# A change to a kernel

A Trainium2 kernel in raw Bass. Each change is traced through the code before it is run; then its result is given, and at the end why.

## The inputs

From the reference program:

~~~python
kernel_name = 'mk_decoder_preln_d1_seqx_r4_2af991'
~~~

The reference program's inputs, by name, type and shape:

~~~text
x: float32 [4, 512, 512]
ctx_2048: float32 [4, 64, 512]
L0_attn_Wq: float32 [2048, 512]
L0_attn_Wk: float32 [2048, 512]
L0_attn_Wv: float32 [2048, 512]
L0_attn_Wa: float32 [16, 512]
L0_attn_Wb: float32 [16, 512]
L0_attn_Wg: float32 [2048, 512]
L0_attn_Wo: float32 [512, 2048]
L0_attn_cw_q: float32 [2048, 4]
L0_attn_cb_q: float32 [2048]
L0_attn_cw_k: float32 [2048, 4]
L0_attn_cb_k: float32 [2048]
L0_attn_cw_v: float32 [2048, 4]
L0_attn_cb_v: float32 [2048]
L0_attn_A_log: float32 [16]
L0_attn_dt_bias: float32 [16]
L0_attn_norm_w: float32 [2048]
L0_xattn_Wq: float32 [512, 512]
L0_xattn_bq: float32 [512]
L0_xattn_Wkv: float32 [512, 1024]
L0_xattn_bkv: float32 [1024]
L0_xattn_Wp: float32 [512, 512]
L0_xattn_bp: float32 [512]
L0_ffn_ln1_w: float32 [512]
L0_ffn_ln2_w: float32 [512]
L0_ffn_wq: float32 [512, 2048]
L0_ffn_wk: float32 [512, 512]
L0_ffn_wv: float32 [512, 512]
L0_ffn_wo: float32 [2048, 512]
L0_ffn_qnorm_w: float32 [2048]
L0_ffn_knorm_w: float32 [512]
L0_ffn_router_w: float32 [512, 8]
L0_ffn_router_bias: float32 [8]
L0_ffn_wg: float32 [8, 512, 256]
L0_ffn_wu: float32 [8, 512, 256]
L0_ffn_wd: float32 [8, 256, 512]
~~~

## The kernel

This version passes the check below. Parts that the changes do not touch are left out, as marked.

~~~python
from contextlib import ExitStack
import concourse.bass as bass
from concourse import mybir
ALU = mybir.AluOpType
ACT = mybir.ActivationFunctionType
AX = mybir.AxisListType
F32 = mybir.dt.float32
F32R = mybir.dt.float32r
BF16 = mybir.dt.bfloat16
P = 128
B, SEQ, DIM = 4, 512, 512
TOK = B * SEQ
TILES = TOK // P
KT = DIM // P
CH = SEQ // P
# ... lines 16 to 37 left out
    def sem(name):
        held.append(nc.alloc_semaphore(f"{prefix}_{name}"))
        return held[-1]
    ctx.callback(release)
    return sem
P_LG, P_BETA, P_NBD, P_G, P_END = 16, 32, 48, 64, 80
# ... lines 44 to 47 left out
def front(nc, x_dram, ctx_dram, X, A, const_dram, parts, ptab, wo, wraw, kf, vi, vs, rows_dram):
    with ExitStack() as ctx:
        sem = semaphores(nc, ctx, "fr")
        def sb(n, s, d=F32):
            return ctx.enter_context(nc.sbuf_tensor(f"fr_{n}", s, d))
# ... lines 53 to 57 left out
        xt = sb("xt", [P, 2, CH, DIM])
# ... lines 59 to 74 left out
        sums = sb("sums", [P, HEADS, TILES])
        rows = sb("rows", [P, 2, P])
# ... lines 77 to 102 left out
        summed, sums_turned, rows_ready, rows_out = sem("summed"), sem("sums_turned"), sem("rows_ready"), sem("rows_out")
# ... lines 104 to 252 left out
        def _(dve):
            n = [0]
            def then(ins):
                n[0] += 1
                ins.then_inc(step, 1)
                dve.wait_ge(step, n[0])
# ... lines 259 to 309 left out
            flat = "p b c h -> p (b c) h"
# ... lines 311 to 353 left out
SB = 16
BK = B * (P // SB)
# ... lines 356 to 359 left out
def delta_heads(nc, xn_parts, A, const_dram, ptab, wo, wraw, osq, og_dram, lo_dram, images_dram, rows_dram):
    with ExitStack() as ctx:
        sem = semaphores(nc, ctx, "gd")
        def sb(n, s, d=F32):
            return ctx.enter_context(nc.sbuf_tensor(f"gd_{n}", s, d))
        cst = sb("cst", [P, 3 * P])
        ident, later, levels = cst[:, 0:P], cst[:, P:2 * P], cst[:, 2 * P:3 * P]
# ... lines 367 to 397 left out
        R = sb("R", [P, B, P])
        U = sb("U", [P, B, P])
        S = sb("S", [P, B, P])
# ... lines 401 to 406 left out
        blank = sb("blank", [BK, SB, SB])
# ... lines 408 to 840 left out
        def _(act):
# ... lines 842 to 851 left out
            def slot(i, c, back, has1, has2, has3, more):
                n = i * CH + c
                par, parm = c % 2, (c + 1) % 2
                h2, h1 = (i if c < 2 else i + 1), (i if c < 3 else i + 1)
# ... lines 856 to 932 left out
        def _(pool):
# ... lines 934 to 947 left out
            def solve(m):
# ... lines 949 to 951 left out
                for j in range(1, STEPS):
                    rows = slice(j + 1, SB)
# ... lines 954 to 961 left out
            def slot(i, c, back, has1, has2, has3, more):
                n = i * CH + c
                par, parm = c % 2, (c + 1) % 2
                h2, c2 = (i if c < 2 else i + 1), (c + 2) % CH
                h1, c1 = (i if c < 3 else i + 1), (c + 1) % CH
                h3, c3 = (i if c < 1 else i + 1), (c + 3) % CH
                if has3:
# ... lines 969 to 974 left out
                    sums = ptab[:, bass.ds(h3, 1), P_LG + c3 * B:P_LG + c3 * B + B].rearrange("p o n -> p (o n)")
# ... lines 976 to 1037 left out
def delta_out(nc, A, X, x_dram, const_dram, osq, wo, kf, vi, vs, wp, kbd, vq, bqb, bpb, xres, rstd, mean, og_dram):
    with ExitStack() as ctx:
        sem = semaphores(nc, ctx, "go")
        def sb(n, s, d=F32):
            return ctx.enter_context(nc.sbuf_tensor(f"go_{n}", s, d))
# ... lines 1043 to 1080 left out
        def _(sp):
            def load(t, s):
                sp.dma_start(ogt[:, s], og_tiles[:, :, bass.ds(t * P, P)]).then_inc(tile_in[s], 16)
            sp.dma_start(ident[:, :], const_dram[:, C_ID:C_ID + P]).then_inc(cst_in, 16)
            load(0, 0)
            load(1, 1)
            for b in range(B):
                sp.dma_start(xres[:, b * CH:(b + 1) * CH, :], x_dram[b * SEQ:(b + 1) * SEQ, :].rearrange("(t p) d -> p t d", p=P)).then_inc(x_in, 16)
# ... lines 1089 to 1099 left out
        def _(pool):
# ... lines 1101 to 1105 left out
            for j in range(GH):
                rows = slice(j * XD, (j + 1) * XD)
                nc.gpsimd.tensor_copy(kbd[rows, 0, :, j * KEYS:(j + 1) * KEYS], kT[rows, :, :]).then_inc(part_ready, 1)
            pool.wait_ge(part_ready, GH)
            for j in range(GH):
                rows = slice(j * XD, (j + 1) * XD)
                nc.gpsimd.tensor_tensor(kbd[rows, 1, :, j * KEYS:(j + 1) * KEYS], kT[rows, :, :],
                                        kbd[rows, 0, :, j * KEYS:(j + 1) * KEYS].bitcast(F32), ALU.subtract).then_inc(part_ready, 1)
# ... lines 1114 to 1183 left out
        def _(dve):
            def rests(t, s):
                for q in range(HQ):
                    hs = slice(q * QH, (q + 1) * QH)
                    dve.wait_ge(lead, t * HQ + q + 1)
                    nc.vector.tensor_tensor(og_parts[1][:, s, hs, :], ogt[:, s, hs, :], og_parts[0][:, s, hs, :].bitcast(F32),
                                            ALU.subtract).then_inc(rest, 1)
# ... lines 1191 to 1200 left out
            for q in range(HQ):
                if q == 2:
                    rests(0, 0)
                for n in pieces(q):
                    dve.wait_ge(w_lead, n + 1)
                    nc.vector.tensor_tensor(wo_parts[1][piece(n)], psW[n % 3][:, :].rearrange("p (h n) -> p h n", h=QH),
                                            wo_parts[0][piece(n)].bitcast(F32), ALU.subtract).then_inc(copied, 1)
# ... lines 1208 to 1212 left out
            def slot(t, i, s, nxt):
# ... lines 1214 to 1220 left out
                nc.vector.bn_stats(stats[:, bass.ds(t, 1), :].rearrange("p o s -> p (o s)"), x_t).then_inc(stat_done, 1)
# ... lines 1222 to 1229 left out
def stage_attn(nc, I, const_dram, wo, kf, vi, vs, osq, og_dram, lo_dram, images_dram, rows_dram):
    A = {k[len("L0_attn_"):]: v for k, v in I.items() if k.startswith("L0_attn_")}
    X = {k[len("L0_xattn_"):]: v for k, v in I.items() if k.startswith("L0_xattn_")}
    with ExitStack() as ctx:
        parts = [ctx.enter_context(nc.sbuf_tensor(f"xn_{n}", [P, KT, TOK], F32R)) for n in ("lead", "rest")]
        ptab = ctx.enter_context(nc.sbuf_tensor("ptab", [P, HEADS, PW], F32))
# ... lines 1236 to 1238 left out
XH, XD = 16, 32
XS_STEP = 8 * TOK // TILES
XS_ROWS = 8 * TOK + P
ROW = DIM + 16
AT_ID, AT_FIRST, AT_SHARE = DIM, DIM + 1, DIM + 2
# ... lines 1244 to 1249 left out
def cross_tiles(nc, X, const_dram, xres, rstd, mean, wp, kbd, vq, bqb, bpb, ahead, xs_dram, out_dram):
    with ExitStack() as ctx:
        sem = semaphores(nc, ctx, "xt")
        def sb(n, s, d=F32):
            return ctx.enter_context(nc.sbuf_tensor(f"xt_{n}", s, d))
# ... lines 1255 to 1257 left out
        xt = sb("xt", [P, 2, DIM])
# ... lines 1259 to 1272 left out
        sums = sb("sums", [P, 2, XH])
# ... lines 1274 to 1277 left out
        blank = sb("blank", [P, ROW])
# ... lines 1279 to 1285 left out
        blank_set, blank_out = sem("blank_set"), sem("blank_out")
        wq_in = sem("wq_in")
        ident_in, ident_ready, out_done = sem("ident_in"), sem("identb"), [sem("out0"), sem("out1")]
# ... lines 1289 to 1296 left out
        def tiles(eng, slot):
            last = TILES - 1
            slot(0, 0, 0, last)
# ... lines 1300 to 1302 left out
            for t in range(TILES - 3, TILES):
                slot(t, t // 2, t % 2, last - t)
# ... lines 1305 to 1307 left out
        def _(sp):
            sp.dma_start(ident[:, :], const_dram[:, C_ID:C_ID + P]).then_inc(ident_in, 16)
# ... lines 1310 to 1312 left out
            def slot(t, i, s, left):
                sp.dma_start(xs_dram[bass.ds(t * XS_STEP, XS_STEP), :].rearrange("(j p) d -> p j d", p=P),
                             blank[:, :].unsqueeze(1).to_broadcast([P, XS_STEP // P, ROW])).then_inc(blank_out, 16)
                sp.wait_ge(y_ready, t + 2)
                sp.dma_start(out_dram[bass.ds(t * P, P), :], y[:, s, :]).then_inc(out_done[s], 16)
            sp.wait_ge(blank_set, 2)
            sp.dma_start(xs_dram[XS_ROWS - P:XS_ROWS, :], blank[:, :]).then_inc(blank_out, 16)
# ... lines 1320 to 1323 left out
            for s in range(2):
                sp.wait_ge(out_done[s], 16 + 8 * TILES)
        @block.gpsimd
        def _(pool):
            def fetch(t, par):
                nc.gpsimd.tensor_tensor(xt[:, par, :], xres[:, bass.ds(t, 1), :].rearrange("p o d -> p (o d)"), bpb[:, :], ALU.add).then_inc(bias_ready, 1)
            def slot(t, i, s, left):
                if left > 0:
                    pool.wait_ge(y_ready, t + 1)
# ... lines 1333 to 1339 stand in the diff
        @block.tensor
        def _(pe):
            def turn_x(t):
                pe.wait_ge(xn_ready, t + 1)
                for k in range(KT):
# ... lines 1345 to 1498 left out
        def _(dve):
            def normalise(t):
# ... lines 1501 to 1503 left out
                nc.vector.tensor_copy(st[:, 1:2], rstd[:, bass.ds(t, 1)]).then_inc(st_ready, 1)
                dve.wait_ge(st_ready, t + 1)
                nc.vector.tensor_scalar(xn[:, :], xres[:, bass.ds(t, 1), :].rearrange("p o d -> p (o d)"), st[:, 0:1], st[:, 1:2],
                                        ALU.subtract, ALU.mult).then_inc(xn_ready, 1)
# ... lines 1508 to 1512 left out
            def quantise(t, par):
# ... lines 1514 to 1522 left out
                nc.vector.tensor_scalar(qi[:, :], qf[:].rearrange("p h d -> p (h d)"), MAGIC, None, ALU.subtract).then_inc(qi_ready, 1)
# ... lines 1524 to 1531 left out
            def integers(t, g):
                dve.wait_ge(exp_done, t * GR + g + 1)
                nc.vector.tensor_scalar(Pi[:, g % 2, :], E[:, g % 2].rearrange("p h n -> p (h n)"), MAGIC, MAGIC,
                                        ALU.add, ALU.subtract).then_inc(p_ready, 1)
# ... lines 1536 to 1542 left out
            def add(t, i, s):
                dve.wait_ge(y_sum, t + 1)
                dve.wait_ge(bias_ready, t + 1)
                dve.wait_ge(out_done[s], i * 16 + 16)
                nc.vector.tensor_tensor(y[:, s, :], psQ[:, :], xt[:, s, :], ALU.add).then_inc(y_ready, 1)
            def slot(t, i, s, left):
# ... lines 1549 to 1567 left out
                nc.vector.reciprocal(rec[:, :], sums[:, s, :]).then_inc(rec_ready, 1)
# ... lines 1569 to 1575 left out
            for s in range(2):
                dve.sem_inc(out_done[s], 16)
# ... lines 1578 to 1597 left out
EXPERTS, INNER = 8, 256
# ... lines 1599 to 1604 left out
def self_project(nc, F, x_dram, const_dram, rope_dram, weights, xn_dram, qk_dram, v_dram, qk_last):
    with ExitStack() as ctx:
        sem = semaphores(nc, ctx, "sp")
        def sb(n, s, d=F32):
            return ctx.enter_context(nc.sbuf_tensor(f"sp_{n}", s, d))
# ... lines 1610 to 1617 left out
        xt = sb("xt", [P, 2, DIM])
# ... lines 1619 to 1632 left out
        spare = wq[:, :, :].rearrange("p k n -> p (k n)")
# ... lines 1634 to 1661 left out
        def _(sp):
            def rows(dram, b, c):
                return dram[bass.ds(b * SEQ + c * P, P), :]
            def load(b, c):
                sp.dma_start(xt[:, c % 2, :], rows(x_dram, b, c)).then_inc(x_in[c % 2], 16)
# ... lines 1667 to 1670 left out
            def slot(t, b, c, head, left):
                s = c % 2
                if left > 0:
                    sp.wait_ge(xn_done, t + 2)
                    sp.dma_start(rows(xn_dram, b, c + 1), xn[:, 1 - s, :]).then_inc(xn_out[1 - s], 16)
# ... lines 1676 to 1681 left out
                sp.dma_start(rows(v_dram, b, c), vt[:, s, :]).then_inc(v_out[s], 16)
            load(0, 0)
            sp.dma_start(ident[:, :], const_dram[:, C_ID:C_ID + P]).then_inc(ident_in, 16)
            sp.dma_start(ln1[:, :], F["ln1_w"].rearrange("(k p) -> p k", p=P), allow_slow_non_contiguous=True).then_inc(ln_in, 16)
            load(0, 1)
            sp.dma_start(qnw[:, :], F["qnorm_w"].partition_broadcast(P)).then_inc(cst_in, 16)
            sp.dma_start(knw[:, :], F["knorm_w"].partition_broadcast(P)).then_inc(cst_in, 16)
            sp.dma_start(rope[:, :, :, :], rope_dram.rearrange("(t p) a n -> p t a n", p=P)).then_inc(cst_in, 16)
            sp.wait_ge(xn_done, 1)
            sp.dma_start(xn_dram[0:P, :], xn[:, 0, :]).then_inc(xn_out[0], 16)
# ... lines 1692 to 1832 left out
        def _(pool):
            def rest_h(t, s):
                pool.wait_ge(h_lead, t + 1)
                nc.gpsimd.tensor_tensor(h_parts[1][:, s], hT[:, :, :], h_parts[0][:, s].bitcast(F32), ALU.subtract).then_inc(h_rest, 1)
# ... lines 1837 to 1853 left out
            nc.gpsimd.tensor_tensor(w_parts[1][:, :, 0, :], raw(0), w_parts[0][:, :, 0, :].bitcast(F32), ALU.subtract).then_inc(w_first, 1)
# ... lines 1855 to 1858 left out
        def _(dve):
            def spreads(t, s):
                dve.wait_ge(x_in[s], (t - s) * 8 + 16)
                nc.vector.bn_stats(bns[:, :], xt[:, s, :]).then_inc(bn_done, 1)
                dve.wait_ge(bn_done, t + 1)
            def norms(t, s):
# ... lines 1865 to 1868 left out
                nc.vector.tensor_scalar(xn[:, s, :], xt[:, s, :], mv[:, 0:1], st[:, 0:1], ALU.subtract, ALU.mult).then_inc(xn_done, 1)
# ... lines 1870 to 1884 left out
            def slot(t, b, c, head, left):
# ... lines 1886 to 1902 left out
                flat = qk[s].rearrange("p h d -> p (h d)")
                for j in range(QN):
                    nc.vector.scalar_tensor_tensor(out=flat[:, j * DIM:(j + 1) * DIM], in0=Bk[j][:, :], scalar=rq[:, 0:1],
# ... lines 1906 to 1909 left out
                nc.vector.scalar_tensor_tensor(out=flat[:, QN * DIM:RT * DIM], in0=Bk[4][:, :], scalar=rq[:, 1:2],
# ... lines 1911 to 1923 left out
            def rest_w(j):
                dve.wait_ge(w_lead, j + 1)
                nc.vector.tensor_tensor(w_parts[1][:, :, j, :], raw(j), w_parts[0][:, :, j, :].bitcast(F32), ALU.subtract).then_inc(w_next, 1)
# ... lines 1927 to 1930 left out
            nc.vector.tensor_tensor(h_parts[1][:, 0], hT[:, :, :], h_parts[0][:, 0].bitcast(F32), ALU.subtract).then_inc(h_rest, 1)
# ... lines 1932 to 1937 left out
class Route:
    def __init__(self, nc, ctx):
        def sb(n, s, d=F32):
            return ctx.enter_context(nc.sbuf_tensor(f"ro_{n}", s, d))
        I32 = mybir.dt.int32
        self.ident, self.upper, self.ones = sb("ident", [P, P]), sb("upper", [P, P]), sb("ones", [P, P])
        self.x1 = sb("x1", [P, CH, DIM])
        self.h2 = sb("h2", [P, CH, ROW])
        sem = semaphores(nc, ctx, "ro")
        self.base_out, self.sent = sem("base_out"), sem("sent")
        self.hT = sb("hT", [P, 2, KT, P])
        self.ln2, self.rw, self.rb = sb("ln2", [P, KT]), sb("rw", [P, KT, EXPERTS]), sb("rb", [P, EXPERTS])
        self.rank, self.first_row = sb("rank", [P, EXPERTS]), sb("first_row", [P, EXPERTS])
        self.ms, self.rs, self.eps, self.half = sb("ms", [P, CH]), sb("rs", [P, CH]), sb("eps", [P, CH]), sb("half", [P, CH])
        self.shape = [P, CH, EXPERTS]
        self.ex, self.key, self.eq, self.two, self.off = (sb(n, self.shape) for n in ("ex", "key", "eq", "two", "off"))
        self.top = sb("top", [P, CH])
        self.total = sb("total", [P, CH])
        self.row = sb("row", [P, 2, CH])
        self.row_i = sb("row_i", [P, 2, TILES], I32)
# ... lines 1958 to 1963 stand in the diff
        return self.h2[:, :, at:at + 1].rearrange("p t o -> p (t o)")
    def per_expert(self, v):
        return v.unsqueeze(1).to_broadcast(self.shape)
def score_keys(nc, then, R, r):
    then(nc.vector.tensor_scalar(R.ex[:], R.ex[:], 1.0, None, ALU.add))
    then(nc.vector.reciprocal(R.sig[:, R.tiles(r), :], R.ex[:]))
    then(nc.vector.tensor_tensor(R.key[:], R.sig[:, R.tiles(r), :], R.per_expert(R.rb[:, :]), ALU.add))
def pick_expert(nc, then, R, r, turn):
    then(nc.vector.tensor_reduce(R.top[:, :], R.key[:], AX.X, ALU.max))
    then(nc.vector.tensor_tensor(R.eq[:], R.key[:], bc(R.top[:, :], EXPERTS), ALU.is_equal))
    then(nc.vector.tensor_tensor(R.eq[:], R.eq[:], R.per_expert(R.rank[:, :]), ALU.mult))
# ... lines 1975 to 1977 left out
def drop_expert(nc, then, R, r):
    then(nc.vector.tensor_scalar(R.eq[:], R.pick[:, 0, R.tiles(r), :], -1e30, None, ALU.mult))
    then(nc.vector.tensor_tensor(R.key[:], R.key[:], R.eq[:], ALU.add))
# ... lines 1981 to 1987 left out
        then(nc.vector.tensor_tensor(R.extra(AT_SHARE + turn), R.row[:, turn, :], R.total[:, :], ALU.mult))
def places(nc, then, R, r, totals, within):
    then(nc.vector.tensor_copy(R.off[:, 0, :], R.count[:, :]))
    for i in range(CH):
# ... lines 1992 to 2003 stand in the diff
            return ctx.enter_context(nc.sbuf_tensor(f"sa_{n}", s, d))
        ident, xt = R.ident, R.x1
        identb = sb("identb", [P, P], BF16)
        negb = sb("negb", [P, P], BF16)
        qT = sb("qT", [P, HEADS, SEQ])
        kT = sb("kT", [P, KV, SEQ])
        q_parts = sb("q_parts", [P, 2, 2, SEQ], F32R)
        k_parts = sb("k_parts", [P, 2, KV, SEQ], F32R)
# ... lines 2012 to 2014 left out
        sums = sb("sums", [P, 2, CH])
# ... lines 2016 to 2019 left out
        o_parts = sb("o_parts", [P, 2, 2, SEQ], F32R)
# ... lines 2021 to 2030 left out
        leads, rests, multiplied = sem("leads"), sem("rests"), sem("multiplied")
        q_lead, q_rest, k_lead, k_rest = sem("q_lead"), sem("q_rest"), sem("k_lead"), sem("k_rest")
        y_sum, x1_ready = sem("ysum"), sem("x1")
        route_in, set_up, sq_done, eps_added, rs_ready, h2_ready, h_turned, hT_ready, logits, ex_done = (
# ... lines 2035 to 2040 stand in the diff
        def cols(b):
            return bass.ds(b * SEQ, SEQ)
        @block.sync
        def _(sp):
            def load_queries(b, g, lo=0, hi=QG, done=None):
                hs = slice(g * QG + lo, g * QG + hi)
                sp.dma_start(qT[:, hs, :], qk_dram[bass.ds(b, 1), hs].rearrange("o h p t -> p (o h) t")).then_inc(done or q_in[g], 16)
            def load_keys(b, lo=0, hi=KV, done=k_in):
                sp.dma_start(kT[:, lo:hi, :], qk_dram[bass.ds(b, 1), HEADS + lo:HEADS + hi].rearrange("o h p t -> p (o h) t")).then_inc(done, 16)
            def load_values(b):
                sp.dma_start(v[:, :, :], v_dram[cols(b), :].rearrange("(t p) d -> p t d", p=P)).then_inc(v_in, 16)
            def load_residual(b):
                sp.dma_start(xt[:, :, :], xn_dram[cols(b), :].rearrange("(t p) d -> p t d", p=P)).then_inc(x_in, 16)
            def load_base(r, i):
                sp.dma_start(R.hT[:, i % 2].rearrange("p k n -> p (k n)"), xb_dram[bass.ds(r * SEQ + i * P, P), :]).then_inc(xb_in[i % 2], 16)
            def batch(b, more):
                if b >= 1:
                    r = b - 1
                    if r == 0:
                        sp.wait_ge(qk_last, 16)
                    else:
                        sp.wait_ge(logits, r)
                    load_base(r, 0)
# ... lines 2064 to 2070 stand in the diff
                    load_residual(b)
                if more:
                    sp.wait_ge(s_sum, (b + 1) * HEADS * 3)
                    load_keys(b + 1)
                    for g in range(HEADS // QG):
# ... lines 2076 to 2081 left out
            sp.dma_start(ident[:, :], const_dram[:, C_ID:C_ID + P]).then_inc(cst_in, 16)
            sp.dma_start(neg[:, :], const_dram[:, C_NEG:C_NEG + P]).then_inc(cst_in, 16)
# ... lines 2084 to 2089 left out
            for g in range(HEADS // QG):
                if g >= 2:
                    sp.wait_ge(wo_ready, (g - 1) * QG)
                sp.dma_start(wo[:, g % 2], F["wo"].rearrange("(h p) n -> p h n", p=P)[:, g * QG:(g + 1) * QG, :]).then_inc(wo_in[g % 2], 16)
            for dst, col in ((R.upper, C_UP), (R.ones, C_ONE)):
                sp.dma_start(dst[:, :], const_dram[:, col:col + P]).then_inc(route_in, 16)
            sp.dma_start(R.rw[:, :, :], F["router_w"].rearrange("(k p) e -> p k e", p=P)).then_inc(route_in, 16)
            sp.dma_start(R.ln2[:, :], F["ln2_w"].rearrange("(k p) -> p k", p=P), allow_slow_non_contiguous=True).then_inc(route_in, 16)
            sp.dma_start(R.rb[:, :], F["router_bias"].partition_broadcast(P)).then_inc(route_in, 16)
# ... lines 2099 to 2101 left out
        def _(pe):
            def scores(b, h):
# ... lines 2104 to 2107 left out
                for r, (bank, tiles) in enumerate(S_BANKS):
                    pe.wait_ge(exp_done, n * 3 + r + 1)
                    for i, col in tiles:
                        w = (i + 1) * P
                        rows = slice(i * P, (i + 1) * P)
                        if i == 0:
                            pe.matmul(Bk[bank][:, col:col + w], qT[:, h, rows], kT[:, h // REP, 0:w], start=True, stop=False)
                        else:
                            for qp, kp in ((1, 0), (0, 1), (0, 0)):
                                pe.matmul(Bk[bank][:, col:col + w], q_parts[:, h % 2, qp, rows], k_parts[:, kp, h // REP, 0:w],
# ... lines 2118 to 2157 left out
            for b in range(B):
                if b >= 2:
                    pe.wait_ge(routed, b - 1)
# ... lines 2161 to 2203 left out
        def _(act):
# ... lines 2205 to 2233 left out
            def square(r, i):
                if i == 0 and r == 0:
                    act.wait_ge(qk_last, 16)
# ... lines 2237 to 2239 left out
                nc.scalar.activation(R.h2[:, i, 0:DIM], xt[:, i, :], ACT.Square, scale=DIM ** -0.5, accum_out=R.ms[:, i:i + 1]).then_inc(sq_done, 1)
            def scale_rows(r, i):
                act.wait_ge(rs_ready, r + 1)
                nc.scalar.activation(R.h2[:, i, 0:DIM], xt[:, i, :], ACT.Copy, scale=R.rs[:, i:i + 1]).then_inc(h2_ready, 1)
# ... lines 2244 to 2282 left out
        def _(pool):
# ... lines 2284 to 2286 left out
            for e in range(EXPERTS):
                nc.gpsimd.memset(R.rank[:, e:e + 1], float(EXPERTS - e)).then_inc(set_up, 1)
                nc.gpsimd.memset(R.first_row[:, e:e + 1], float(e * TOK - 1)).then_inc(set_up, 1)
            for h in range(HEADS):
# ... lines 2291 to 2297 left out
                nc.gpsimd.tensor_tensor(wo_parts[1][:, h, :], raw, wo_parts[0][:, h, :].bitcast(F32), ALU.subtract).then_inc(wo_ready, 1)
            pool.wait_ge(set_up, 2 * EXPERTS + 3)
            for r in range(B - 1):
# ... lines 2301 to 2306 left out
                else:
                    pool.wait_ge(qk_last, 16)
                    nc.gpsimd.memset(R.h2[:, :, DIM + 4:ROW], 0.0).then_inc(marked, 1)
                nc.gpsimd.iota(R.h2[:, :, AT_ID:AT_ID + 1].bitcast(mybir.dt.int32), [[P, CH], [1, 1]], base=r * SEQ, channel_multiplier=1).then_inc(marked, 1)
                pool.wait_ge(h2_ready, (r + 1) * CH)
                for i in range(CH):
                    pool.wait_ge(xb_in[i % 2], (r * 2 + i // 2 + 1) * 16)
# ... lines 2314 to 2319 stand in the diff
                        nc.gpsimd.indirect_dma_start(xs_dram, bass.IndirectOffsetOnAxis(R.row_i[:, j, n:n + 1], 0), R.h2[:, i, :], None).then_inc(R.sent, 16)
        @block.vector
        def _(dve):
            def maxima(n, par):
                for r, (bank, tiles) in enumerate(S_BANKS):
# ... lines 2325 to 2334 left out
            def probabilities(n, par):
                dve.wait_ge(exp_done, n * 3 + 6)
                nc.vector.reciprocal(rec[:, :], sums[:, par, :]).then_inc(rec_ready, 1)
# ... lines 2338 to 2347 left out
            def rest_k(b, kv):
                dve.wait_ge(k_lead, b * KV + kv + 1)
                nc.vector.tensor_tensor(k_parts[:, 1, kv, :], kT[:, kv, :], k_parts[:, 0, kv, :].bitcast(F32), ALU.subtract).then_inc(k_rest, 1)
            def rest_q(b, h):
                dve.wait_ge(q_lead, b * HEADS + h + 1)
                nc.vector.tensor_tensor(q_parts[:, h % 2, 1, :], qT[:, h, :], q_parts[:, h % 2, 0, :].bitcast(F32), ALU.subtract).then_inc(q_rest, 1)
            def rest_o(b, h):
                dve.wait_ge(leads, b * HEADS + h + 1)
                nc.vector.tensor_tensor(part(o_parts, h, 1), qT[:, h, :], part(o_parts, h, 0).bitcast(F32), ALU.subtract).then_inc(rests, 1)
# ... lines 2357 to 2363 left out
            def then(ins):
                done[0] += 1
                ins.then_inc(step, 1)
                dve.wait_ge(step, done[0])
# ... lines 2368 to 2373 left out
            def batch(b, more):
# ... lines 2375 to 2385 left out
                for h in range(2, HEADS):
                    rest_o(b, h)
                    if b >= 1:
                        r = b - 1
                        if h == 2:
                            dve.wait_ge(route_in, 16 * 5)
                            dve.wait_ge(base_added, (r + 1) * CH)
# ... lines 2393 to 2404 left out
                        elif h == 9:
                            pick_expert(nc, then, R, r, 1)
                            nc.vector.tensor_tensor(R.two[:], R.pick[:, 0, R.tiles(r), :], R.pick[:, 1, R.tiles(r), :], ALU.add).then_inc(chosen, 1)
                        elif h == 10:
                            shares(nc, then, R, r)
                        elif h == 11:
                            dve.wait_ge(ranked, r + 1)
                            places(nc, then, R, r, counts(1), counts(2))
# ... lines 2413 to 2418 stand in the diff
                for i in range(CH):
                    dve.wait_ge(y_sum, b * CH + i + 1)
                    nc.vector.tensor_tensor(xt[:, i, :], Bk[Y_BANKS[i]][:, :], xt[:, i, :], ALU.add).then_inc(x1_ready, 1)
            split(0)
            for b in range(B):
                batch(b, b + 1 < B)
MT = (2 * TOK - EXPERTS) // P + EXPERTS
EARLY = (2 * SEQ * (B - 1) - EXPERTS * (P - 1) + P - 1) // P
# ... lines 2427 to 2433 stand in the diff
            return ctx.enter_context(nc.sbuf_tensor(f"ms_{n}", s, d))
        I32 = mybir.dt.int32
        ident = R.ident
        xb = sb("xb", [P, CH, DIM])
        count = sb("count", [P, EXPERTS])
# ... lines 2439 to 2441 left out
        order_i = sb("order_i", [P, MT], I32)
        order = sb("order", [P, MT])
        after = sb("after", [P, MT, EXPERTS])
        owner = sb("owner", [P, MT])
        owner_i = sb("owner_i", [P, MT], I32)
        row = sb("row", [P, MT])
        row_i = sb("row_i", [P, MT], I32)
# ... lines 2449 to 2453 left out
        xr = sb("xr", [P, SLOTS, ROW])
# ... lines 2455 to 2459 left out
        y = sb("y", [P, YS, DIM])
# ... lines 2461 to 2465 left out
        w_in, w_ready, xb_in = [sem(f"w_in{e}") for e in range(EXPERTS)], sem("w_ready"), sem("xb_in")
        sent = sem("sent")
        sq_done, eps_added, rs_ready, h2_ready, h_turned, h_weighed, logits, ex_done, order_set = (
            sem(x) for x in ("sq", "eps_added", "rs", "h2", "h_turned", "h_weighed", "logits", "ex", "order"))
        step, chosen, ranked, routed, owned, marked = (sem(x) for x in ("step", "chosen", "ranked", "routed", "owned", "marked"))
# ... lines 2471 to 2477 stand in the diff
        turns = [psY[0], psY[1], bankA, psG[1]]
        route_hT = [R.hT[:, 0], R.hT[:, 1], rT[:, 0], rT[:, 1]]
        @block.sync
        def _(sp):
            def load_weights(e):
                for j, name in enumerate(("wg", "wu")):
                    sp.dma_start(wgu[:, e, :, j * INNER:(j + 1) * INNER], F[name][e].rearrange("(k p) n -> p k n", p=P)).then_inc(w_in[e], 16)
                sp.dma_start(wd[:, e, :, :], F["wd"][e].rearrange("(k p) n -> p k n", p=P)).then_inc(w_in[e], 16)
# ... lines 2486 to 2488 left out
            def load(j):
                if j >= SLOTS:
                    sp.wait_ge(summed, 16 * (j - SLOTS + 1))
# ... lines 2492 to 2495 left out
                sp.dma_start(xr[:, j % SLOTS, :], xs_dram[bass.ds(at, P), :]).then_inc(xr_got[j % SLOTS], 16)
            load_weights(0)
            sp.wait_ge(R.sent, 16 * 2 * CH * last)
# ... lines 2499 to 2504 left out
            for i in range(CH):
                sp.dma_start(xb[:, i, :], xb_dram[(last * CH + i) * P:(last * CH + i + 1) * P, :]).then_inc(xb_in, 16)
            for e in range(2, EXPERTS):
                load_weights(e)
                landed(e - 1)
                load(e + 1)
# ... lines 2511 to 2523 stand in the diff
            pool.wait_ge(order_set, 1)
            nc.gpsimd.tensor_copy(order[:, :], order_i[:, :]).then_inc(order_set, 1)
            pool.wait_ge(sq_done, CH)
            nc.gpsimd.tensor_tensor(R.rs[:, :], R.ms[:, :], R.eps[:, :], ALU.add).then_inc(eps_added, 1)
            pool.wait_ge(eps_added, 1)
            nc.gpsimd.tensor_tensor(R.rs[:, :], R.rs[:, :], R.half[:, :], ALU.pow).then_inc(rs_ready, 1)
            pool.wait_ge(R.sent, 16 * 2 * CH * last)
            nc.gpsimd.iota(R.h2[:, :, AT_ID:AT_ID + 1].bitcast(I32), [[P, CH], [1, 1]], base=last * SEQ, channel_multiplier=1).then_inc(marked, 1)
            pool.wait_ge(marked, 1)
            pool.wait_ge(h2_ready, CH)
            pool.wait_ge(xb_in, 16 * CH)
            for i in range(CH):
                nc.gpsimd.tensor_tensor(R.x1[:, i, :], R.x1[:, i, :], xb[:, i, :], ALU.add).then_inc(base_added, 1)
            def add(j):
                if j > 0:
# ... lines 2539 to 2545 stand in the diff
            pool.wait_ge(routed, 1)
            for j in range(2):
                for i in range(CH):
                    n = last * CH + i
                    nc.gpsimd.indirect_dma_start(xs_dram, bass.IndirectOffsetOnAxis(R.row_i[:, j, n:n + 1], 0), R.h2[:, i, :], None).then_inc(sent, 16)
            for j in range(2, MT):
                if j == EARLY:
                    pool.wait_ge(base_out, 16 * CH)
                add(j)
        @block.scalar
        def _(act):
            for i in range(CH):
                nc.scalar.activation(y[:, i, :], R.x1[:, i, :], ACT.Square, scale=DIM ** -0.5, accum_out=R.ms[:, i:i + 1]).then_inc(sq_done, 1)
            act.wait_ge(R.sent, 16 * 2 * CH * last)
            act.wait_ge(rs_ready, 1)
            act.wait_ge(sq_done, CH)
            for i in range(CH):
                nc.scalar.activation(R.h2[:, i, 0:DIM], R.x1[:, i, :], ACT.Copy, scale=R.rs[:, i:i + 1]).then_inc(h2_ready, 1)
            act.wait_ge(logits, 1)
            nc.scalar.activation(R.ex[:], psL[:, 0], ACT.Exp, scale=-1.0).then_inc(ex_done, 1)
            def move_out(j):
                act.wait_ge(y_sum, j + 1)
                act.wait_ge(weighted, j + 1)
                if j >= YS:
                    act.wait_ge(summed, 16 * (j - YS + 1))
                nc.scalar.activation(y[:, j % YS, :], psY[j % 2][:, :], ACT.Copy, scale=weight[:, j:j + 1]).then_inc(y_ready, 1)
# ... lines 2572 to 2580 left out
        def _(pe):
# ... lines 2582 to 2588 left out
            def down(j, e):
# ... lines 2590 to 2592 left out
                for k in range(IT):
                    mm = pe.matmul(psY[j % 2][:, :], aT[:, j % 2, k, :], wd[:, bass.ds(e, 1), k, :].rearrange("p o n -> p (o n)"), start=(k == 0), stop=(k == IT - 1))
# ... lines 2595 to 2615 left out
            def ranks_last():
                pe.wait_ge(chosen, 1)
                pe.matmul(psL[:, 1], R.ones[:, :], R.two[:], start=True, stop=True)
                pe.matmul(psL[:, 2], R.upper[:, :], R.two[:], start=True, stop=True).then_inc(ranked, 1)
# ... lines 2620 to 2653 left out
        def _(dve):
            n = [0]
            def then(ins):
                n[0] += 1
                ins.then_inc(step, 1)
                dve.wait_ge(step, n[0])
# ... lines 2660 to 2701 left out
            def weigh(j):
# ... lines 2703 to 2706 left out
                nc.vector.tensor_tensor(weight[:, j:j + 1], part[:, j, 0:1], part[:, j, 1:2], ALU.add).then_inc(weighted, 1)
# ... lines 2708 to 2723 left out
            for j in range(MT):
# ... lines 2725 to 2733 left out
                if j == 0:
                    dve.wait_ge(ex_done, 1)
                    score_keys(nc, then, R, last)
                    pick_expert(nc, then, R, last, 0)
                elif j == 1:
                    drop_expert(nc, then, R, last)
                    pick_expert(nc, then, R, last, 1)
                    nc.vector.tensor_tensor(R.two[:], R.pick[:, 0, R.tiles(last), :], R.pick[:, 1, R.tiles(last), :], ALU.add).then_inc(chosen, 1)
                elif j == 2:
                    shares(nc, then, R, last)
                    dve.wait_ge(ranked, 1)
                    places(nc, then, R, last, psL[:, 1], psL[:, 2])
                    expert_rows(nc, then, R, last)
                    nc.vector.tensor_copy(R.row_i[:, :, R.tiles(last)], R.row[:]).then_inc(routed, 1)
# ... lines 2748 to 2753 left out
def stage_self(nc, I, x_dram, const_dram, rope_dram, weights, xn_dram, qk_dram, v_dram, qk_last):
    F = {k[len("L0_ffn_"):]: v for k, v in I.items() if k.startswith("L0_ffn_")}
    self_project(nc, F, x_dram, const_dram, rope_dram, weights, xn_dram, qk_dram, v_dram, qk_last)
def build(nc, I, out):
    og_dram = nc.dram_tensor("gated_outputs", (HEADS * P, TOK), F32, kind="Internal").ap()
# ... lines 2759 to 2765 stand in the diff
    images_dram = [nc.dram_tensor(n, (2, B, P + 1, P), F32, kind="Internal").ap() for n in ("inverse_image", "turned_image")]
    A = {k[len("L0_attn_"):]: v for k, v in I.items() if k.startswith("L0_attn_")}
    X = {k[len("L0_xattn_"):]: v for k, v in I.items() if k.startswith("L0_xattn_")}
    outer = ExitStack()
    qk_last = semaphores(nc, outer, "qk")("last")
    with ExitStack() as ctx:
# ... lines 2772 to 2776 left out
        with nc.sbuf_tensor("x_wo", [P, KT, HEADS * P], F32, side="right") as raw:
            wo = raw[:, :, :]
            stage_attn(nc, I, I["const"], wo, kf, vi, vs, osq, og_dram, lo_dram, images_dram, rows_dram)
# ... lines 2780 to 2784 left out
        delta_out(nc, A, X, I["x"], I["const"], osq, wo, kf, vi, vs, wp, kbd, vq, bqb, bpb, xres, rstd, mean, og_dram)
        weights = projections(nc, ctx)
        ahead = [(w[:, :, :], I["L0_ffn_" + n].rearrange("(k p) n -> p k n", p=P)) for w, n in zip(weights, ("wq", "wk", "wv"))]
        cross_tiles(nc, X, I["const"], xres, rstd, mean, wp, kbd, vq, bqb, bpb, ahead, xs_dram, xb_dram)
        held.close()
        stage_self(nc, I, xb_dram, I["const"], I["rope"], weights, xn_dram, qk_dram, v_dram, qk_last)
# ... lines 2791 to 2798 stand in the diff
    r = np.arange(P)
    c = np.zeros((P, C_W), np.float32)
    c[:, C_ID:C_ID + P] = np.eye(P)
    c[:, C_UP:C_UP + P] = r[:, None] <= r[None, :]
# ... lines 2803 to 2811 left out
def rope_table():
# ... lines 2813 to 2815 left out
    ang = np.arange(SEQ, dtype=np.float32)[:, None] * freq[None, :].astype(np.float32)
    cos, sin = np.cos(ang), np.sin(ang)
    return np.stack([np.concatenate([cos, cos], 1), np.concatenate([-sin, sin], 1)], 1).astype(np.float32)
def kernel(**inputs):
# ... lines 2820 to 2823 left out
    arrays, I = {}, {}
    def give(name, a):
        arrays[f"in_{name}"] = a
        I[name] = nc.dram_tensor(f"in_{name}", a.shape, mybir.dt.from_np(a.dtype), kind="ExternalInput").ap()
# ... lines 2828 to 2832 left out
    give("const", shape_constants())
    give("rope", rope_table())
    out = nc.dram_tensor("out", (TOK, DIM), F32, kind="ExternalOutput").ap()
    build(nc, I, out)
    got = run(nc, [arrays], core_ids=[0]).results[0]["out"]
    return got.reshape(B, SEQ, DIM)
~~~

## The check

Each version is built for the chip and then run in the instruction-level simulator with its race detector on. The run must end, and the outputs must be finite and agree with the reference within bounds. A version can fail by a data race, a semaphore race, a deadlock, NaN or inf, wrong values, a read of memory that it has not written, or a refusal by the build. The simulator fills memory that was never written with NaN and refuses most reads of bytes that still belong to an earlier tile.

## Change 1, to the kernel above

~~~diff
--- before.py
+++ after.py
@@ -1333,7 +1333,7 @@
                     fetch(t + 1, 1 - s)
             nc.gpsimd.memset(blank[:, :], 0.0).then_inc(blank_set, 1)
             pool.wait_ge(blank_set, 1)
-            nc.gpsimd.iota(blank[:, AT_ID:AT_ID + 1].bitcast(mybir.dt.int32), [[1, 1]], base=TOK, channel_multiplier=1).then_inc(blank_set, 1)
+            nc.gpsimd.iota(blank[:, AT_ID:AT_ID + 1].bitcast(mybir.dt.int32), [[1, 1]], base=0, channel_multiplier=1).then_inc(blank_set, 1)
             pool.wait_ge(ident_in, 16)
             fetch(0, 0)
             tiles(pool, slot)
@@ -1958,6 +1958,8 @@
         self.sig, self.place = sb("sig", [P, TILES, EXPERTS]), sb("place", [P, TILES, EXPERTS])
         self.pick = sb("pick", [P, 2, TILES, EXPERTS])
         self.count = sb("count", [P, EXPERTS])
+        self.token = sb("token", [P, 3])
+        self.spare, self.spare_i = sb("spare", [P, 2, EXPERTS]), sb("spare_i", [P, EXPERTS], I32)
     def tiles(self, r):
         return slice(r * CH, (r + 1) * CH)
     def extra(self, at):
@@ -1992,12 +1994,22 @@
         to = R.off[:, i + 1, :] if i + 1 < CH else R.count[:, :]
         then(nc.vector.tensor_tensor(to, R.off[:, i, :], totals[:, i, :], ALU.add))
     then(nc.vector.tensor_tensor(R.place[:, R.tiles(r), :], R.off[:], within, ALU.add))
+def spare_rows(nc, then, R):
+    token, key, routed = R.token, R.key[:, 0, :], R.two[:, 0, :]
+    then(nc.vector.tensor_copy(token[:, 0:1], R.h2[:, 0, AT_ID:AT_ID + 1].bitcast(mybir.dt.int32)))
+    then(nc.vector.tensor_scalar(token[:, 1:2], token[:, 0:1], -1.0, float(P), ALU.mult, ALU.add))
+    then(nc.vector.tensor_scalar(token[:, 2:3], token[:, 0:1], float(EXPERTS * TOK), None, ALU.add))
+    then(nc.vector.tensor_scalar(R.spare[:, 0], key, token[:, 1:2], None, ALU.add))
+    then(nc.vector.tensor_scalar(R.spare[:, 1], R.spare[:, 0], -1.0, token[:, 2:3], ALU.mult, ALU.add))
+    then(nc.vector.tensor_tensor(R.spare[:, 1], R.spare[:, 1], routed, ALU.mult))
+    then(nc.vector.tensor_tensor(R.spare[:, 0], R.spare[:, 0], R.spare[:, 1], ALU.add))
+    then(nc.vector.tensor_scalar(R.spare[:, 0], R.spare[:, 0], float(ROW), float(AT_ID), ALU.mult, ALU.add))
 def expert_rows(nc, then, R, r):
     then(nc.vector.tensor_tensor(R.key[:], R.place[:, R.tiles(r), :], R.per_expert(R.first_row[:, :]), ALU.add))
     for turn in range(2):
         then(nc.vector.tensor_tensor(R.eq[:], R.pick[:, turn, R.tiles(r), :], R.key[:], ALU.mult))
         then(nc.vector.tensor_reduce(R.row[:, turn, :], R.eq[:], AX.X, ALU.add))
-def self_attention(nc, F, R, const_dram, xn_dram, qk_dram, v_dram, xb_dram, acc_dram, xs_dram, qk_last):
+def self_attention(nc, F, R, const_dram, xn_dram, qk_dram, v_dram, xb_dram, out_dram, xs_dram, qk_last):
     with ExitStack() as ctx:
         sem = semaphores(nc, ctx, "sa")
         def sb(n, s, d=F32):
@@ -2035,6 +2047,7 @@
             sem(x) for x in ("route_in", "set_up", "sq", "eps_added", "rs", "h2", "h_turned", "hT", "logits", "ex"))
         step, chosen, ranked, routed = (sem(x) for x in ("step", "chosen", "ranked", "routed"))
         k_first, q_first = sem("k_first"), sem("q_first")
+        spared, padded = sem("spared"), sem("padded")
         xb_in, base_added, marked = [sem("xb_in0"), sem("xb_in1")], sem("base_added"), sem("marked")
         block = ctx.enter_context(nc.Block())
         Y_BANKS = (3, 4, 5, 6)
@@ -2064,7 +2077,7 @@
                     load_base(r, 1)
                     for i in range(CH):
                         sp.wait_ge(base_added, r * CH + i + 1)
-                        sp.dma_start(acc_dram[bass.ds(r * SEQ + i * P, P), :], xt[:, i, :]).then_inc(R.base_out, 16)
+                        sp.dma_start(out_dram[bass.ds(r * SEQ + i * P, P), :], xt[:, i, :]).then_inc(R.base_out, 16)
                         if i + 2 < CH:
                             load_base(r, i + 2)
                     sp.wait_ge(R.base_out, (r + 1) * CH * 16)
@@ -2314,6 +2327,13 @@
                     nc.gpsimd.tensor_tensor(xt[:, i, :], xt[:, i, :], R.hT[:, i % 2].rearrange("p k n -> p (k n)"), ALU.add).then_inc(base_added, 1)
                 pool.wait_ge(marked, r + 2)
                 pool.wait_ge(routed, r + 1)
+                if r == 0:
+                    pool.wait_ge(spared, 1)
+                    cells = xs_dram.rearrange("r (c o) -> (r c) o", o=1)
+                    for e in range(EXPERTS):
+                        nc.gpsimd.indirect_dma_start(cells, bass.IndirectOffsetOnAxis(R.spare_i[:, e:e + 1], 0),
+                                                     R.h2[:, 0, AT_ID:AT_ID + 1], None).then_inc(padded, 16)
+                    pool.wait_ge(padded, 16 * EXPERTS)
                 for j in range(2):
                     for i in range(CH):
                         n = r * CH + i
@@ -2413,6 +2433,10 @@
                         elif h == 12:
                             expert_rows(nc, then, R, r)
                             nc.vector.tensor_copy(R.row_i[:, :, R.tiles(r)], R.row[:]).then_inc(routed, 1)
+                            if r == 0:
+                                dve.wait_ge(marked, 2)
+                                spare_rows(nc, then, R)
+                                nc.vector.tensor_copy(R.spare_i[:, :], R.spare[:, 0]).then_inc(spared, 1)
                 if more:
                     split(b + 1)
                 dve.wait_ge(x_in, b * 16 + 16)
@@ -2427,7 +2451,7 @@
 LATE = MT - EARLY
 SLOTS = 12
 YS = 8
-def moe_sparse(nc, F, R, xb_dram, acc_dram, xs_dram, out_dram):
+def moe_sparse(nc, F, R, xb_dram, xs_dram, out_dram):
     with ExitStack() as ctx:
         sem = semaphores(nc, ctx, "ms")
         def sb(n, s, d=F32):
@@ -2471,7 +2495,7 @@
         xr_in, xr_turned, hT_ready, gu_sum, silu_done, a_ready, a_turned, aT_ready, y_sum, y_ready = (
             sem(x) for x in ("xr_in", "xrturned", "hT", "gusum", "silu", "a", "aturned", "aT", "ysum", "y"))
         xr_got = [sem(f"xr_in{k}") for k in range(SLOTS)]
-        weighted, summed, base_added, base_out, out_done = (sem(x) for x in ("weighted", "summed", "base_added", "base_out", "out"))
+        weighted, summed, base_added, base_out = (sem(x) for x in ("weighted", "summed", "base_added", "base_out"))
         block = ctx.enter_context(nc.Block())
         last = B - 1
         psA = bankA[:, 0:IT * P].rearrange("p (k n) -> p k n", k=IT)
@@ -2511,13 +2535,10 @@
             landed(EXPERTS - 1)
             for i in range(CH):
                 sp.wait_ge(base_added, i + 1)
-                sp.dma_start(acc_dram[(last * CH + i) * P:(last * CH + i + 1) * P, :], R.x1[:, i, :]).then_inc(base_out, 16)
+                sp.dma_start(out_dram[(last * CH + i) * P:(last * CH + i + 1) * P, :], R.x1[:, i, :]).then_inc(base_out, 16)
             for j in range(EXPERTS + 1, MT):
                 load(j)
             sp.wait_ge(summed, 16 * MT)
-            flat = [t[0:TOK, :].rearrange("(p k) d -> p (k d)", p=P) for t in (out_dram, acc_dram)]
-            sp.dma_start(flat[0], flat[1]).then_inc(out_done, 16)
-            sp.wait_ge(out_done, 16)
         @block.gpsimd
         def _(pool):
             nc.gpsimd.iota(order_i[:, :], [[1, MT]], base=0, channel_multiplier=0).then_inc(order_set, 1)
@@ -2539,7 +2560,7 @@
                     pool.wait_ge(summed, 16 * j)
                 pool.wait_ge(y_ready, j + 1)
                 rows = xr[:, j % SLOTS, AT_ID:AT_ID + 1].bitcast(I32)
-                nc.gpsimd.indirect_dma_start(acc_dram, bass.IndirectOffsetOnAxis(rows, 0), y[:, j % YS, :], None, compute_op=ALU.add).then_inc(summed, 16)
+                nc.gpsimd.indirect_dma_start(out_dram, bass.IndirectOffsetOnAxis(rows, 0), y[:, j % YS, :], None, compute_op=ALU.add).then_inc(summed, 16)
             pool.wait_ge(R.base_out, 16 * CH * last)
             add(0)
             add(1)
@@ -2759,7 +2780,6 @@
     qk_dram = nc.dram_tensor("turned_queries_keys", (B, HEADS + KV, DH, SEQ), F32, kind="Internal").ap()
     v_dram, xn_dram = (nc.dram_tensor(n, (TOK, DIM), F32, kind="Internal").ap() for n in ("values", "normalised"))
     xs_dram = nc.dram_tensor("expert_rows", (XS_ROWS, ROW), F32, kind="Internal").ap()
-    acc_dram = nc.dram_tensor("sums", (TOK + P, DIM), F32, kind="Internal").ap()
     xb_dram = nc.dram_tensor("after_cross", (TOK, DIM), F32, kind="Internal").ap()
     rows_dram = nc.dram_tensor("decay_sums", (HEADS, CH, B, P), F32, kind="Internal").ap()
     lo_dram = nc.dram_tensor("triangles", (2, B, P + 1, P), F32, kind="Internal").ap()
@@ -2791,8 +2811,8 @@
     F = {k[len("L0_ffn_"):]: v for k, v in I.items() if k.startswith("L0_ffn_")}
     with ExitStack() as ctx:
         R = Route(nc, ctx)
-        self_attention(nc, F, R, I["const"], xn_dram, qk_dram, v_dram, xb_dram, acc_dram, xs_dram, qk_last)
-        moe_sparse(nc, F, R, xb_dram, acc_dram, xs_dram, out)
+        self_attention(nc, F, R, I["const"], xn_dram, qk_dram, v_dram, xb_dram, out, xs_dram, qk_last)
+        moe_sparse(nc, F, R, xb_dram, xs_dram, out)
     outer.close()
 def shape_constants():
     import numpy as np
~~~

### Trace

1. Hunks in order.
- `blank` iota: base TOK becomes 0.
- `Route`: adds `token` [P,3], `spare` [P,2,8], `spare_i` [P,8] int32.
- New `spare_rows`: reads `R.h2`, `R.key`, `R.two`; writes `token` and `spare`.
- `self_attention`: `acc_dram` becomes `out_dram`; semaphores `spared` and `padded` are added.
- Base rows are stored to `out_dram`.
- Pool, r == 0: waits `spared`, sends eight indirect DMAs of one cell per partition into `xs_dram`, waits `padded`.
- DVE, h == 12, r == 0: waits `marked`, runs `spare_rows`, copies into `spare_i`.
- `moe_sparse`: `acc_dram`, the final copy and `out_done` go; accumulation targets `out_dram`.
- `build`: `acc_dram` goes; both calls change.

2. Why were padding ids TOK+p? `acc_dram` had TOK+P rows, and blank rows accumulated into its tail. `out` has only TOK = 2048 rows. The new blank ids are 0..127 and stay in bounds. In the fill, `"(j p) d -> p j d"` gives row n the id n % 128.

3. Can a padding id repeat a real id inside one accumulating DMA? The Trainium skill's DMA page says a repeated destination in one accumulate keeps just one addend, so a zero row could erase a real one. Expert e owns rows from e*2048, and tokens arrive in ascending order. Tiles past the first of an expert hold ranks above 128, whose tokens are at least 128, so ids 0..127 cannot collide. Only first tiles with fewer than 128 real rows are exposed. `spare_rows` has to cover exactly those.

4. Arithmetic of `spare_rows` at r = 0. `key` = `place + first_row` = e*2048 - 1 + c, where c counts routed tokens 0..t, since `c[:, C_UP...] = r <= c` is an inclusive sum. `token[1]` = 128 - t. `spare0` = e*2048 + 127 + c - t. For an unrouted t, t + 1 - c is its unrouted rank u, giving e*2048 + 128 - u.
Example: tokens 0 and 2 routed, k = 2. Token 1: c = 1, row +127. Token 3: c = 2, row +126. Token 127: c = 2, row +2. Rows k..127 are filled once each. With k = 0, rows 0..127; with k = 128, none.
A routed token gets `spare1` = 16384 + t - spare0, and the sum is 16384 + t, in the tail.

5. Is every resulting first tile unique? Rows 0..k-1 hold routed tokens below 128. Later real tokens, at least 128, overwrite some of rows k and up. The remaining rows hold distinct unrouted tokens below 128. All 128 ids differ. The tail block holds id t at row 16384+t, also distinct. Repeats between tiles are serialised by `pool.wait_ge(summed, 16 * j)`.

6. Is the offset exact? The largest is 16511*528 + 512 = 8,718,320, below 2^24, so fp32 and the int32 copy are exact. `cells` has 16512*528 = 8,718,336 elements, so it is in bounds. `"r (c o) -> (r c) o"` on a contiguous tensor gives row size 1.

7. Inputs of `spare_rows`. `R.key` was last written by `expert_rows`, which only reads it afterwards. `R.two` came from `pick_expert` results at h == 9 and is overwritten only in the next batch. `count`, the first `off`, must start at 0; its memset lies in omitted lines, though `set_up` totals 2*EXPERTS+3 before use. The id cell is int32 p + r*SEQ, which at r = 0 is p. `dve.wait_ge(marked, 2)` needs both the memset and the iota, the only two increments so far. The cells written, DIM and DIM+4 upward, are disjoint.

8. Can Pool rewrite the id while DVE reads it? The iota of r = 1 comes after `pool.wait_ge(spared, 1)` on the same queue, and `spared` follows every `then`. `marked` cannot reach 3 before DVE passes its wait. The final copy reads `spare[:,0]` after a `then` wait, which closes the same-engine hazard.

9. Circular wait? Pool issues the memset and iota before waiting for `routed`; DVE increments `routed` and then waits for the already issued `marked`. DVE needs nothing more from Pool before it raises `spared`. `padded` receives 8*16 = 128, and 128 is waited for.

10. Operands: an int32 SBUF source copied to an F32 [P,1], F32 pointer scalars of [P,1], an immediate combined with a pointer. All are in SBUF with full partitions and 4-byte alignment. The indirect DMA is on GpSimd, as required, and its source's last dim has step 1. Growth is about 108 bytes per partition, and two semaphores are added.

11. Are the eight padding DMAs ordered among themselves? There is no wait between them. Expert regions are disjoint, but token t is routed to two experts, so two DMAs both write cell (16384+t, 512). The skill says one queue does not order DMAs. Both writes carry the same four bytes, t, already there from the blank fill, so the value cannot change. Whether the detector records indirect destinations by actual address is not shown. The printed real-row scatters are also mutually unordered, but their rows are disjoint, so they settle only that a whole-tensor comparison is not made. This stays the open risk.

12. Against the real rows: `pool.wait_ge(padded, 16 * EXPERTS)` precedes the scatters, so an overwritten spare id cannot win. Loads in the last stage wait for `R.sent`, which follows. The blank fill ends in the earlier stage, with its final wait omitted.

13. Does `out` hold base rows before accumulation? `R.base_out` at 16*CH*last = 192 covers twelve token tiles, including tokens 0..127, and it is waited for before `add(0)`. Last-batch rows wait `base_out, 16*CH` at j == EARLY. Padding adds into tokens 0..127, whose base exists. The blank row has x = 0 and zero shares; the lines computing `part` are omitted, but padding weight inputs other than the id are unchanged.

14. The removed copy's only waits, on `out_done`, go with it; `sp.wait_ge(summed, 16 * MT)` still ends the kernel. Call arguments match both new signatures.

15. Weighing: ids, bounds, ordering and values hold. The riskiest new access is the padding scatter. Against the real rows it is closed by the `padded` wait; among its own DMAs only equal bytes in the tail overlap. A pass is forecast, with a reported data race as the main alternative.

Verdict before the run: it passes the check (chance of passing: 66 in 100).

### Result

The version failed with a data race.

~~~text
RaceCondition: Single-core race (core 0)
WRITE(expert_rows) without proper synchronization with prior op WRITE(expert_rows) that updates sa_padded to 16, but this WRITE only waited on sa_padded >= 0 since its last clear or decrement (64 increments before that are not counted). Both are SDMA packets (numbered per (queue, engine) ring, over the whole run, in the order their producers registered them): prior is packet #0 on SWDGE queue 0 (qPoolDynamic) engine 0; current is packet #2 on SWDGE queue 0 (qPoolDynamic) engine 0: same ring (engine 0), but no packet from #0 up to (not including) #2 carries DMB or WB, and a bit on the later pac [cut]
Prior Instruction I-14835 :  PL DMACopy out=[dt.float32@expert_rows_set:[[1, 8718336], [1, 1]]] in=[dt.float32@ro_h2_set+512:[[2112, 128], [1, 1]], dt.int32@ro_spare_i_set:[[8, 128], [1, 1]], R[Pool_last_index_14833]] queue=qPoolDynamic mode=Copy oob_is_err=True cce_op=AluOpType.bypass single_packet=False ant_dge_precooked=False  update:S[sa_padded]+=16
Current Instruction I-14841 :  PL DMACopy out=[dt.float32@expert_rows_set:[[1, 8718336], [1, 1]]] in=[dt.float32@ro_h2_set+512:[[2112, 128], [1, 1]], dt.int32@ro_spare_i_set+2:[[8, 128], [1, 1]], R[Pool_last_index_14839]] queue=qPoolDynamic mode=Copy oob_is_err=True cce_op=AluOpType.bypass single_packet=False ant_dge_precooked=False  update:S[sa_padded]+=16
Prior Instruction Traceback:
  File 
~~~

## Trying a fix

Step 11 found this fault: I-14835 (`spare_i`, e = 0) and I-14841 (`+2`, e = 2) both write a tail cell of `expert_rows`, with `sa_padded` waited only >= 0. Each padding DMA needs the previous one's full count; equal bytes do not excuse it.

~~~diff
--- before.py
+++ after.py
@@ -2334,5 +2334,5 @@
                         nc.gpsimd.indirect_dma_start(cells, bass.IndirectOffsetOnAxis(R.spare_i[:, e:e + 1], 0),
                                                      R.h2[:, 0, AT_ID:AT_ID + 1], None).then_inc(padded, 16)
-                    pool.wait_ge(padded, 16 * EXPERTS)
+                        pool.wait_ge(padded, 16 * (e + 1))
                 for j in range(2):
                     for i in range(CH):
~~~

The wait inside the loop lets each padding DMA start only after all earlier ones have landed, so shared tail cells are written in order. The last wait is still for 128, so the real-row scatters stay behind all eight. Only increments already issued are waited for, so no deadlock arises. What remains is a hidden second fault in the new row arithmetic or in accumulation into `out`, where omitted lines choose tiles and weights; this is judged less likely than a pass. Chance of passing: 86 in 100.

The patched version passed the check.

The run confirms that a wait for `16 * (e + 1)` after each padding DMA removes the race, and the check reports no second fault; the patched version was not run on a chip. The patch cures the fault by real order. It gives up the overlap of the eight small DMAs, those that share no token included. A tail address in `spare_rows` that differs per expert would be another place to mend.

## Why change 1 failed

The deciding rule, in the message and in the Trainium skill's DMA page: one queue does not by itself order two writes; the order that a kernel author has is a wait on the completion semaphore. Before the change no padding scatter existed; the blank fill gave the ids, and the real-row scatters go to disjoint rows. By the code, both racing writes carry the same id, already there from the fill, so either order leaves equal bytes; no chip run shows it.

The trace in hindsight. Step 11 found the exact collision: "two DMAs both write cell (16384+t, 512)", with no wait between them. It then let equal bytes carry the verdict: "so the value cannot change". The check lists a data race as a failure by itself, and nothing printed exempts writes of the same value. Step 11 also left open whether destinations are compared by actual address, yet by actual address the two cells coincide. Step 15 repeated the discount, "only equal bytes in the tail overlap", and forecast a pass. The formula `16384 + t`, free of e, together with two picks per token and a single wait after the loop, showed the race before the run. The patched version supplies the missing waits and leaves that formula as it was.

To carry over. When a change sends unwanted entries of several unsynchronised indirect DMAs to a dump area, check that the dump address differs per DMA as well as per partition, or that a wait separates the DMAs; equal data spares the values but not the race check.
